# A change to a kernel

A Trainium2 kernel in Tile. Each change is traced through the code before it is run; then its result is given, and at the end why.

## The inputs

From the reference program:

~~~python
kernel_name = 'mk_adj_ffn_d1_adj_256_0109b4'
~~~

The reference program's inputs, by name, type and shape:

~~~text
x: float32 [32, 512, 256]
adj: int32 [512, 512]
L0_gnn_mlp1_w: float32 [256, 512]
L0_gnn_mlp1_b: float32 [512]
L0_gnn_mlp2_w: float32 [512, 256]
L0_gnn_mlp2_b: float32 [256]
L0_gnn_W_fc: float32 [512, 512]
L0_gnn_a_fc: float32 [1024, 1]
L0_gnn_W_hand: float32 [256, 256]
L0_gnn_a_hand: float32 [512, 1]
L0_ffn_W_fx: float32 [256, 512]
L0_ffn_b_fx: float32 [512]
L0_ffn_W_x: float32 [256, 512]
L0_ffn_b_x: float32 [512]
L0_ffn_W_slice: float32 [64, 64]
L0_ffn_b_slice: float32 [64]
L0_ffn_W_q: float32 [64, 64]
L0_ffn_W_k: float32 [64, 64]
L0_ffn_W_v: float32 [64, 64]
L0_ffn_W_out: float32 [512, 256]
L0_ffn_b_out: float32 [256]
L0_ffn_temperature: float32 [1, 8, 1, 1]
~~~

## The kernel

This version passes the check below. Lines that stand in the diff are not repeated here, as marked.

~~~python
from contextlib import ExitStack
import concourse.bass as bass
import concourse.tile as tile
from concourse import mybir
from concourse.masks import make_identity
from concourse._compat import with_exitstack
F32 = mybir.dt.float32
I32 = mybir.dt.int32
# ... lines 9 to 17 stand in the diff
    tc: tile.TileContext,
    x,
    adj,
    mlp1_w,
    mlp1_b,
    mlp2_w,
    mlp2_b,
    W_fc,
    a_fc,
    W_hand,
    a_hand,
    W_fx,
    b_fx,
    W_x,
    b_x,
    W_slice,
    b_slice,
    W_q,
    W_k,
    W_v,
    W_out,
    b_out,
# ... lines 40 to 48 stand in the diff
    HEADS = temperature.shape[1]
    G = W_slice.shape[1]
    C = W_slice.shape[0]
# ... lines 52 to 222 stand in the diff
            nc.vector.tensor_scalar(
                dst[:, t, :D], src[:, t, :], mv[:, t, 0:1], rstd[:, t : t + 1],
                op0=OP.subtract, op1=OP.mult,
            )
    def transpose_features(src, dst):
        for k in range(KD):
            pt = tr_tile([P, N])
            for t in range(NT):
                nc.tensor.transpose(pt[:, ts(t)], src[:, t, ts(k)], ident)
            if k % 2:
                nc.vector.tensor_copy(dst[:, k, :], pt)
            else:
                nc.scalar.copy(dst[:, k, :], pt)
    def elu_elu(parts, m, u):
        (v0, rd0, cols0), (v1, rd1, cols1) = parts
        nc.vector.tensor_scalar(u[:, cols0], v0, rd0, None, op0=OP.mult)
        nc.scalar.activation(u[:, cols1], v1, AF.Copy, scale=rd1)
        nc.vector.tensor_scalar(m, u, 0.0, None, op0=OP.min)
# ... lines 241 to 256 stand in the diff
                nc.tensor.matmul(
# ... lines 258 to 265 stand in the diff
                for k in range(KH):
                    nc.tensor.matmul(
                        pm, o0T[:, k, ts(t)], wfc[:, k, s, :], start=(k == 0), stop=(k == KH - 1)
                    )
                if s:
# ... lines 271 to 296 stand in the diff
                nc.tensor.transpose(
# ... lines 298 to 305 stand in the diff
            )
            nc.vector.scalar_tensor_tensor(
# ... lines 308 to 322 stand in the diff
                for j in range(NT):
                    nc.tensor.matmul(
# ... lines 325 to 345 stand in the diff
                nc.tensor.matmul(
# ... lines 347 to 354 stand in the diff
                nc.tensor.matmul(
                    pm, o2T[:, k, ts(t)], wh[:, k, :], start=(k == 0), stop=(k == KD - 1)
                )
            if t % 2:
# ... lines 359 to 383 stand in the diff
            if i % 2:
# ... lines 385 to 448 stand in the diff
                nc.tensor.matmul(
                    pm, xnT[:, k, ts(t)], weff[:, k, :], start=(k == 0), stop=(k == KD - 1)
                )
# ... lines 452 to 488 stand in the diff
            for p in range(NP):
                nc.tensor.transpose(pt[:, ts(p)], s1[:, p, ts(k)], ident)
# ... lines 491 to 501 stand in the diff
                nc.tensor.matmul(
                    pm[:, p, :], wfx[:, k, ts(p)], s1T[:, k, ts(p)],
                    start=(p == 0 and k == 0), stop=False,
                )
        nc.tensor.matmul(pm, bfx, nrow, start=False, stop=True)
# ... lines 507 to 521 stand in the diff
            for s in range(2):
# ... lines 523 to 551 stand in the diff
            for s in range(2):
                p = 2 * p2 + s
                nc.tensor.matmul(pg[:, s, :], attT[:, p, :], vo[:, p, :], start=True, stop=True)
            for s in range(2):
                p = 2 * p2 + s
# ... lines 557 to 580 stand in the diff
    "L0_gnn_mlp1_w",
    "L0_gnn_mlp1_b",
    "L0_gnn_mlp2_w",
    "L0_gnn_mlp2_b",
    "L0_gnn_W_fc",
    "L0_gnn_a_fc",
    "L0_gnn_W_hand",
    "L0_gnn_a_hand",
    "L0_ffn_W_fx",
    "L0_ffn_b_fx",
    "L0_ffn_W_x",
    "L0_ffn_b_x",
    "L0_ffn_W_slice",
    "L0_ffn_b_slice",
    "L0_ffn_W_q",
    "L0_ffn_W_k",
    "L0_ffn_W_v",
    "L0_ffn_W_out",
    "L0_ffn_b_out",
    "L0_ffn_temperature",
]
_OUTS = [((32, 512, 256), "float32")]
def kernel(**inputs):
    import numpy as _np
    import concourse.bacc as _bacc
    import concourse.tile as _tile
    from concourse import mybir as _mybir
    from concourse.bass_utils import run_bass_kernel_spmd as _run
    nc = _bacc.Bacc("TRN2", target_bir_lowering=False, num_devices=1)
    arrays, args = {}, []
    for name in _INS:
        a = _np.ascontiguousarray(inputs[name])
        arrays[f"in_{name}_dram"] = a
        args.append(
            nc.dram_tensor(
                f"in_{name}_dram", a.shape, _mybir.dt.from_np(a.dtype), kind="ExternalInput"
            ).ap()
        )
    for i, (shape, dtype) in enumerate(_OUTS):
        dt = _mybir.dt.from_np(_np.dtype(dtype))
        args.append(nc.dram_tensor(f"out_{i}_dram", shape, dt, kind="ExternalOutput").ap())
    with _tile.TileContext(nc) as tc:
        adj_ffn_kernel(tc, *args)
    r = _run(nc, [arrays], core_ids=[0])
    got = tuple(r.results[0][f"out_{i}_dram"] for i in range(len(_OUTS)))
    return got[0]
~~~

## The check

Each version is built for the chip and then run in the instruction-level simulator with its race detector on. The run must end, and the outputs must be finite and agree with the reference within bounds. A version can fail by a data race, a semaphore race, a deadlock, NaN or inf, wrong values, a read of memory that it has not written, or a refusal by the build. The simulator fills memory that was never written with NaN and refuses most reads of bytes that still belong to an earlier tile. Tile gives a tile its slot at its first write; tiles of one tag take their slots in the order in which the code first writes them, while other ready work may be reordered; a deadlock over slots is found when the kernel is built.

## Change 1, to the kernel above

~~~diff
--- before.py
+++ after.py
@@ -9,9 +9,196 @@
 AF = mybir.ActivationFunctionType
 OP = mybir.AluOpType
 AX = mybir.AxisListType
+ENGINES = ("tensor", "vector", "scalar", "gpsimd", "sync")
 P = 128
 ALPHA = 0.2
 MASKED = -4.5e16
+class Recorder:
+    SIGNAL = 0.06
+    DRAIN = 0.17
+    KEPT = 1
+    AHEAD = 3
+    def __init__(self, nc):
+        self.nc, self.ops, self.logs, self.age, self.stage = nc, [], {}, -1, 0
+        for engine in ENGINES:
+            setattr(self, engine, _Recording(self, engine))
+    def _region(self, ap):
+        if ap.space == bass.MemoryType.PSUM:
+            return 0, P, 1
+        (pitch, parts), *rest = ap.ap
+        first, start = divmod(ap.offset, pitch)
+        starts, run = [start], 1
+        for step, count in rest:
+            if step == 1:
+                run = count
+            elif step:
+                starts = [s + step * i for s in starts for i in range(count)]
+        bits = 0
+        for s in starts:
+            for w in range(s // 64, (s + run - 1) // 64 + 1):
+                bits |= 1 << w
+        return first, first + parts, bits
+    def take(self, engine, method, args, kwargs):
+        outs, ins = list(args[:1]), [x for x in args[1:] if isinstance(x, bass.AP)]
+        for key, x in kwargs.items():
+            if isinstance(x, bass.AP):
+                (outs if key in ("out", "accum_out") else ins).append(x)
+        op = _Op(engine, method, args, kwargs, self.age, self.stage, len(self.ops))
+        op.cost, op.lag = self._cost(op, outs[0], ins)
+        before = {}
+        for aps, writes in ((ins, False), (outs, True)):
+            for ap in aps:
+                if ap.space == bass.MemoryType.DRAM:
+                    continue
+                lo, hi, bits = self._region(ap)
+                log = self.logs.setdefault(ap.tensor.name, _Log(ap, self.age))
+                op.logs.add(log)
+                kept = []
+                for entry in log.entries:
+                    other, olo, ohi, obits, owrites = entry
+                    if other is op:
+                        kept.append(entry)
+                        continue
+                    if (writes or owrites) and olo < hi and lo < ohi and obits & bits:
+                        before[other.index] = other
+                    if not (writes and lo <= olo and ohi <= hi and not obits & ~bits):
+                        kept.append(entry)
+                kept.append((op, lo, hi, bits, writes))
+                log.entries = kept
+        for other in before.values():
+            other.after.append(op)
+        self.ops.append(op)
+    def _cost(self, op, out, ins):
+        def words(ap):
+            return ap.size() // ap.ap[0][1]
+        n = words(out)
+        if op.method == "dma_start":
+            return 0.1, 2.5 + out.size() * 4 / 180e3
+        if op.engine == "tensor":
+            one = max(n / 1200 + 0.002, 0.109)
+            return (one if op.method == "transpose" else 2 * one), self.DRAIN
+        if op.engine == "scalar":
+            pointers = sum(isinstance(op.kwargs.get(k), bass.AP) for k in ("bias", "scale"))
+            return 0.16 + n / 1200 + 0.09 * pointers + 0.19 * ("accum_out" in op.kwargs), 0.0
+        if op.engine == "vector":
+            n = max([n] + [words(x) for x in ins])
+            single = op.method in ("tensor_copy", "tensor_scalar")
+            fast = single and all(x.space != bass.MemoryType.PSUM for x in ins)
+            pointers = sum(words(x) == 1 for x in ins) if n > 1 else 0
+            return 0.15 + n / (1920 if fast else 960) + 0.065 * pointers, 0.0
+        if n < 16:
+            return 0.1 if op.method == "memset" else 0.7, 0.0
+        return 0.2 + n / (480 if op.method == "tensor_tensor" else 960), 0.0
+    def _schedule(self, ops, key):
+        free, slots, turn = dict.fromkeys(ENGINES, 0.0), {}, {}
+        waiting = {e: [] for e in ENGINES}
+        left, logs, users, until, ages = {}, {}, {}, {}, {}
+        for op in ops:
+            left[op] = 0
+        for op in ops:
+            ages[op.age] = ages.get(op.age, 0) + 1
+            op.ready = 0.0
+            for later in op.after:
+                if later in left:
+                    left[later] += 1
+            for log in op.logs:
+                logs.setdefault(log.name, log)
+                users[log] = users.get(log, 0) + 1
+        for log in logs.values():
+            slots.setdefault(log.tag, [0.0] * log.bufs)
+            turn.setdefault(log.queue, []).append(log)
+        for op in ops:
+            if not left[op]:
+                waiting[op.engine].append(op)
+        oldest = min(ages)
+        def start_of(op):
+            t = op.ready
+            for log in op.logs:
+                if log not in until:
+                    kept = self.KEPT if log.bufs > self.KEPT and op.age > oldest and log.psum else 0
+                    if len(slots[log.tag]) <= kept or turn[log.queue][0] is not log:
+                        return None
+                    t = max(t, min(slots[log.tag]))
+            return t
+        done = []
+        while len(done) < len(ops):
+            best = None
+            for e in ENGINES:
+                can = [
+                    (s, op)
+                    for op in waiting[e]
+                    if op.age <= oldest + self.AHEAD and (s := start_of(op)) is not None
+                ]
+                if not can:
+                    continue
+                t = max(free[e], min(s for s, _ in can))
+                one = min((key(op), op.index, op) for s, op in can if s <= t)
+                best = min(best or (t, *one), (t, *one))
+            if best is None:
+                raise RuntimeError("no operation can start")
+            t, _, _, op = best
+            waiting[op.engine].remove(op)
+            for log in op.logs:
+                if log not in until:
+                    slots[log.tag].remove(min(slots[log.tag]))
+                    turn[log.queue].pop(0)
+                    until[log] = 0.0
+            op.start, op.end = t, t + op.cost + op.lag
+            free[op.engine] = t + op.cost
+            for log in op.logs:
+                users[log] -= 1
+                until[log] = max(until[log], op.end)
+                if not users[log]:
+                    slots[log.tag].append(until[log] + self.SIGNAL)
+            for later in op.after:
+                if later not in left:
+                    continue
+                if later.engine != op.engine:
+                    at = op.end + self.SIGNAL
+                else:
+                    at = t + op.cost if op.engine == "tensor" else op.end
+                later.ready = max(later.ready, at)
+                left[later] -= 1
+                if not left[later]:
+                    waiting[later.engine].append(later)
+            ages[op.age] -= 1
+            while not ages.get(oldest, 1):
+                oldest += 1
+            done.append(op)
+        return done
+    def order(self):
+        work, turns = {}, {}
+        for op in self.ops:
+            stage = op.age, op.stage
+            turns[op] = work.get(stage, 0.0)
+            work[stage] = turns[op] + (op.cost if op.engine == "tensor" else 0.0)
+        for op in self.ops:
+            turns[op] = op.age + op.stage + turns[op] / (work[op.age, op.stage] or 1.0)
+        return self._schedule(self.ops, turns.get)
+    def emit(self):
+        for op in self.order():
+            getattr(getattr(self.nc, op.engine), op.method)(*op.args, **op.kwargs)
+class _Log:
+    def __init__(self, ap, age):
+        tensor = ap.tensor
+        self.name, self.tag, self.bufs = tensor.name, tensor.tag, tensor.tag_meta.bufs
+        self.psum = ap.space == bass.MemoryType.PSUM
+        self.queue = self.tag, age if self.psum else 0
+        self.entries = []
+class _Op:
+    def __init__(self, engine, method, args, kwargs, age, stage, index):
+        self.engine, self.method, self.args, self.kwargs = engine, method, args, kwargs
+        self.age, self.stage, self.index = age, stage, index
+        self.logs, self.after = set(), []
+    def __lt__(self, other):
+        return self.index < other.index
+class _Recording:
+    def __init__(self, recorder, engine):
+        self._recorder, self._engine = recorder, engine
+    def __getattr__(self, method):
+        def take(*args, **kwargs):
+            self._recorder.take(self._engine, method, args, kwargs)
+        return take
 @with_exitstack
 def adj_ffn_kernel(
     ctx: ExitStack,
@@ -40,9 +227,9 @@
     temperature,
     out,
 ):
-    nc = tc.nc
     B, N, D = x.shape
     HID = mlp1_w.shape[1]
+    HH = HID // 2
     NT = N // P
     KD = D // P
     KH = HID // P
@@ -52,171 +239,172 @@
     INNER = HEADS * C
     NP = INNER // P
     assert G == C == 64 and HEADS * G == 512 and N == 512 and HID == 512 and D == 256
-    const = ctx.enter_context(tc.tile_pool(name="const", bufs=1))
-    psum = ctx.enter_context(tc.tile_pool(name="psum", bufs=2, space=bass.MemoryType.PSUM))
+    nc = Recorder(tc.nc)
+    sbuf = ctx.enter_context(tc.tile_pool(name="sbuf", bufs=1))
+    psum = ctx.enter_context(tc.tile_pool(name="psum", bufs=1, space=bass.MemoryType.PSUM))
     def ts(i, n=P):
         return slice(i * n, (i + 1) * n)
+    def new(name, shape, bufs=1, tag=None, dtype=F32):
+        return sbuf.tile(list(shape), dtype, name=name, tag=tag or name, bufs=bufs)
     def mm_tile(shape):
         return psum.tile(shape, F32, tag="mm", name="mm", bufs=5)
     def tr_tile(shape):
         return psum.tile(shape, F32, tag="tr", name="tr", bufs=2)
     def sm_tile(shape):
         return psum.tile(shape, F32, tag="sm", name="sm", bufs=1)
+    def med(name, shape=(P, 4, 256)):
+        return new(name, shape, bufs=2, tag="med")
+    def row(name, shape=(P, 512)):
+        return new(name, shape, bufs=2)
+    def small(name, shape):
+        return new(name, shape, bufs=3)
     def bcast_dram(ap, n):
         return bass.AP(tensor=ap.tensor, offset=ap.offset, ap=[[0, P], [1, n]])
-    xin = ctx.enter_context(tc.tile_pool(name="xin", bufs=3))
     xt = {}
     def load_x(b):
         if b < B:
-            xt[b] = xin.tile([P, NT, D], F32, name="xt")
+            xt[b] = new("xt", [P, NT, D], bufs=2)
             nc.sync.dma_start(xt[b], x[b].rearrange("(t p) d -> p t d", p=P))
+    ident = new("ident", [P, P])
+    nc.gpsimd.memset(ident, 0.0)
+    nc.gpsimd.affine_select(
+        out=ident, in_=ident, compare_op=OP.not_equal, fill=1.0, base=0,
+        pattern=[[-1, P]], channel_multiplier=1,
+    )
     load_x(0)
-    w1 = const.tile([P, KD, HID], F32, name="w1")
+    w1 = new("w1", [P, KD, HID])
     nc.sync.dma_start(w1, mlp1_w.rearrange("(k p) f -> p k f", p=P))
-    b1 = const.tile([P, KH], F32, name="b1")
+    b1 = new("b1", [P, KH])
     nc.scalar.dma_start(b1, mlp1_b.rearrange("(m p) -> p m", p=P))
-    HH = HID // 2
-    wfc = const.tile([P, KH, 2, HH + 1], F32, name="wfc")
+    wfc = new("wfc", [P, KH, 2, HH + 1])
     for s in range(2):
         nc.scalar.dma_start(
             wfc[:, :, s, :HH], W_fc[:, ts(s, HH)].rearrange("(k p) f -> p k f", p=P)
         )
-    w2 = const.tile([P, KH, D], F32, name="w2")
+    w2 = new("w2", [P, KH, D])
     nc.sync.dma_start(w2, mlp2_w.rearrange("(k p) f -> p k f", p=P))
-    b2 = const.tile([P, KD], F32, name="b2")
+    b2 = new("b2", [P, KD])
     nc.scalar.dma_start(b2, mlp2_b.rearrange("(m p) -> p m", p=P))
-    wh = const.tile([P, KD, D + 2], F32, name="wh")
+    wh = new("wh", [P, KD, D + 2])
     nc.sync.dma_start(wh[:, :, :D], W_hand.rearrange("(k p) f -> p k f", p=P))
-    wfx = const.tile([P, KD, INNER], F32, name="wfx")
+    wfx = new("wfx", [P, KD, INNER])
     nc.scalar.dma_start(wfx, W_fx.rearrange("(k p) f -> p k f", p=P))
-    bfx = const.tile([NP, P], F32, name="bfx")
+    bfx = new("bfx", [NP, P])
     nc.scalar.dma_start(bfx, b_fx.rearrange("(p f) -> p f", p=NP))
-    bout = const.tile([P, D], F32, name="bout")
+    bout = new("bout", [P, D])
     nc.sync.dma_start(bout, bcast_dram(b_out, D))
-    ident = const.tile([P, P], F32, name="ident")
-    make_identity(nc, ident)
-    ones = const.tile([P, 1], F32, name="ones")
-    nc.vector.memset(ones, 1.0)
-    neg1 = const.tile([P, 1], F32, name="neg1")
+    neg1 = new("neg1", [P, 1])
     nc.vector.memset(neg1, -1.0)
-    mhalf = const.tile([P, NT], F32, name="mhalf")
+    mhalf = new("mhalf", [P, NT])
     nc.vector.memset(mhalf, -0.5)
-    pick = const.tile([NP, NP, P], F32, name="pick")
-    nc.vector.tensor_copy(pick, ident[:NP, :NP, None].to_broadcast([NP, NP, P]))
-    tokbd = const.tile([P, NP, P], F32, name="tokbd")
+    tokbd = new("tokbd", [P, NP, P])
     nc.gpsimd.memset(tokbd, 0.0)
-    qbd = const.tile([P, NP, P], F32, name="qbd")
+    qbd = new("qbd", [P, NP, P])
     nc.gpsimd.memset(qbd, 0.0)
-    attbd = const.tile([P, NP, P], F32, name="attbd")
+    attbd = new("attbd", [P, NP, P])
     nc.gpsimd.memset(attbd, 0.0)
-    mbias = const.tile([P, NT, N], F32, name="mbias")
-    weff = const.tile([P, KD, INNER], F32, name="weff")
-    beff = const.tile([P, INNER], F32, name="beff")
-    wvo = const.tile([P, NP, D], F32, name="wvo")
-    wqk = const.tile([P, P], F32, name="wqk")
-    with tc.tile_pool(name="setup", bufs=1) as sp:
-        for a, width in ((a_fc, HID), (a_hand, D)):
-            ab = sp.tile([P, 2, HID], F32, tag="ab", name="ab", bufs=2)
-            nc.sync.dma_start(
-                ab[:, :, :width],
-                bass.AP(tensor=a.tensor, offset=a.offset, ap=[[0, P], [width, 2], [1, width]]),
-            )
-            for k in range(width // P):
-                for s in range(2):
-                    scr = sp.tile([P, HID], F32, tag="scr", name="scr", bufs=2)
-                    if width == HID:
-                        w_k, wa = wfc[:, k, :, :HH], wfc[:, k, s, HH : HH + 1]
-                        a_s = ab[:, s, :].rearrange("p (s f) -> p s f", s=2)
-                        scr_k = scr.rearrange("p (s f) -> p s f", s=2)
-                    else:
-                        w_k, wa = wh[:, k, :D], wh[:, k, D + s : D + s + 1]
-                        a_s, scr_k = ab[:, s, :D], scr[:, :D]
-                    nc.vector.scalar_tensor_tensor(
-                        scr_k, w_k, 1.0, a_s, op0=OP.mult, op1=OP.mult, accum_out=wa
-                    )
-        adjt = sp.tile([P, NT, N], I32, name="adjt")
-        nc.sync.dma_start(adjt, adj.rearrange("(t p) j -> p t j", p=P))
-        for t in range(NT):
-            nc.vector.tensor_scalar(mbias[:, t, :], adjt[:, t, :], 0.0, None, op0=OP.is_gt)
-            nc.vector.tensor_scalar(
-                mbias[:, t, :], mbias[:, t, :], -1.0, -MASKED, op0=OP.add, op1=OP.mult
-            )
-        temp = sp.tile([P, HEADS], F32, name="temp")
-        nc.sync.dma_start(temp, bcast_dram(temperature, HEADS))
-        nc.vector.tensor_scalar(temp, temp, 0.1, 5.0, op0=OP.max, op1=OP.min)
-        rtemp = sp.tile([P, HEADS], F32, name="rtemp")
-        nc.vector.reciprocal(rtemp, temp)
-        rtemp_b = rtemp[:, :, None].to_broadcast([P, HEADS, G])
-        ws2 = sp.tile([P, P], F32, name="ws2")
-        nc.vector.memset(ws2, 0.0)
+    mbias = new("mbias", [P, NT, N])
+    weff = new("weff", [P, KD, INNER])
+    beff = new("beff", [P, INNER])
+    wvo = new("wvo", [P, NP, D])
+    wqk = new("wqk", [P, P])
+    for a, width in ((a_fc, HID), (a_hand, D)):
+        ab = med("ab", (P, 2, HID))
+        nc.sync.dma_start(
+            ab[:, :, :width],
+            bass.AP(tensor=a.tensor, offset=a.offset, ap=[[0, P], [width, 2], [1, width]]),
+        )
+        for k in range(width // P):
+            for s in range(2):
+                scr = row("m")
+                if width == HID:
+                    w_k, wa = wfc[:, k, :, :HH], wfc[:, k, s, HH : HH + 1]
+                    a_s = ab[:, s, :].rearrange("p (s f) -> p s f", s=2)
+                    scr_k = scr.rearrange("p (s f) -> p s f", s=2)
+                else:
+                    w_k, wa = wh[:, k, :D], wh[:, k, D + s : D + s + 1]
+                    a_s, scr_k = ab[:, s, :D], scr[:, :D]
+                nc.vector.scalar_tensor_tensor(
+                    scr_k, w_k, 1.0, a_s, op0=OP.mult, op1=OP.mult, accum_out=wa
+                )
+    adjt = new("adjt", [P, NT, N], tag="w", dtype=I32)
+    nc.sync.dma_start(adjt, adj.rearrange("(t p) j -> p t j", p=P))
+    for t in range(NT):
+        nc.vector.tensor_scalar(mbias[:, t, :], adjt[:, t, :], 0.0, None, op0=OP.is_gt)
+        nc.vector.tensor_scalar(
+            mbias[:, t, :], mbias[:, t, :], -1.0, -MASKED, op0=OP.add, op1=OP.mult
+        )
+    temp = new("temp", [P, HEADS])
+    nc.sync.dma_start(temp, bcast_dram(temperature, HEADS))
+    nc.vector.tensor_scalar(temp, temp, 0.1, 5.0, op0=OP.max, op1=OP.min)
+    rtemp = new("rtemp", [P, HEADS])
+    nc.vector.reciprocal(rtemp, temp)
+    rtemp_b = rtemp[:, :, None].to_broadcast([P, HEADS, G])
+    setup = new("setup", [P, 7, P], tag="p2T")
+    free = iter(range(7))
+    def twice(src):
+        t = setup[:, next(free), :]
+        nc.vector.memset(t, 0.0)
         for s in range(2):
-            nc.sync.dma_start(ws2[ts(s, C), ts(s, G)], W_slice)
-        wx = sp.tile([P, KD, INNER], F32, name="wx")
-        nc.sync.dma_start(wx, W_x.rearrange("(k p) f -> p k f", p=P))
-        bxc = sp.tile([P, NP], F32, name="bxc")
-        nc.scalar.dma_start(bxc, b_x.rearrange("(m p) -> p m", p=P))
-        bsl = sp.tile([P, G], F32, name="bsl")
-        nc.scalar.dma_start(bsl, bcast_dram(b_slice, G))
-        for k in range(KD):
-            pt = tr_tile([P, INNER])
-            for p in range(NP):
-                nc.tensor.transpose(pt[:, ts(p)], wx[:, k, ts(p)], ident)
-            wxT = sp.tile([P, INNER], F32, tag="wxT", name="wxT", bufs=2)
-            nc.scalar.copy(wxT, pt)
-            pw = mm_tile([P, INNER])
-            for p in range(NP):
-                nc.tensor.matmul(pw[:, ts(p)], wxT[:, ts(p)], ws2, start=True, stop=True)
-            nc.vector.tensor_tensor(
-                weff[:, k, :].rearrange("p (h g) -> p h g", g=G),
-                pw.rearrange("p (h g) -> p h g", g=G), rtemp_b, op=OP.mult,
-            )
-        pb = mm_tile([P, INNER])
+            nc.sync.dma_start(t[ts(s, C), ts(s, C)], src)
+        return t
+    def twice_transposed(src):
+        pt = tr_tile([P, P])
+        nc.tensor.transpose(pt, twice(src), ident)
+        tT = setup[:, next(free), :]
+        nc.scalar.copy(tT, pt)
+        return tT
+    ws2 = twice(W_slice)
+    wx = new("wx", [P, KD, INNER], tag="med", bufs=2)
+    nc.sync.dma_start(wx, W_x.rearrange("(k p) f -> p k f", p=P))
+    bxc = new("bxc", [P, NP])
+    nc.scalar.dma_start(bxc, b_x.rearrange("(m p) -> p m", p=P))
+    bsl = new("bsl", [P, G])
+    nc.scalar.dma_start(bsl, bcast_dram(b_slice, G))
+    for k in range(KD):
+        pt = tr_tile([P, INNER])
         for p in range(NP):
-            bxb = sp.tile([P, P], F32, tag="bxb", name="bxb", bufs=2)
-            nc.vector.tensor_copy(bxb, bxc[:, p : p + 1].to_broadcast([P, P]))
-            nc.tensor.matmul(pb[:, ts(p)], bxb, ws2, start=True, stop=True)
-        beff3 = beff.rearrange("p (h g) -> p h g", g=G)
+            nc.tensor.transpose(pt[:, ts(p)], wx[:, k, ts(p)], ident)
+        wxT = row("u")
+        nc.scalar.copy(wxT, pt)
+        pw = mm_tile([P, INNER])
+        for p in range(NP):
+            nc.tensor.matmul(pw[:, ts(p)], wxT[:, ts(p)], ws2, start=True, stop=True)
         nc.vector.tensor_tensor(
-            beff3, pb.rearrange("p (h g) -> p h g", g=G),
-            bsl[:, None, :].to_broadcast([P, HEADS, G]), op=OP.add,
+            weff[:, k, :].rearrange("p (h g) -> p h g", g=G),
+            pw.rearrange("p (h g) -> p h g", g=G), rtemp_b, op=OP.mult,
         )
-        nc.vector.tensor_tensor(beff3, beff3, rtemp_b, op=OP.mult)
-        def twice_transposed(name, src):
-            t = sp.tile([P, P], F32, name=name)
-            nc.vector.memset(t, 0.0)
-            for s in range(2):
-                nc.sync.dma_start(t[ts(s, C), ts(s, C)], src)
-            pt = tr_tile([P, P])
-            nc.tensor.transpose(pt, t, ident)
-            tT = sp.tile([P, P], F32, name=name + "T")
-            nc.scalar.copy(tT, pt)
-            return tT
-        wqT = twice_transposed("wq2", W_q)
-        wkT = twice_transposed("wk2", W_k)
-        pw = mm_tile([P, P])
-        nc.tensor.matmul(pw, wqT, wkT, start=True, stop=True)
-        nc.vector.tensor_copy(wqk, pw)
-        wv2T = twice_transposed("wv2", W_v)
-        wo = sp.tile([P, NP, D], F32, name="wo")
-        nc.scalar.dma_start(wo, W_out.rearrange("(k p) f -> p k f", p=P))
-        for p in range(NP):
-            pv = mm_tile([P, D])
-            nc.tensor.matmul(pv, wv2T, wo[:, p, :], start=True, stop=True)
-            nc.vector.tensor_copy(wvo[:, p, :], pv)
-    work = ctx.enter_context(tc.tile_pool(name="work", bufs=1))
-    small = ctx.enter_context(tc.tile_pool(name="small", bufs=3))
-    def big(name, shape=(P, 4, 512)):
-        return work.tile(list(shape), F32, tag="big", name=name, bufs=6)
-    def med(name, shape=(P, 4, 256)):
-        return work.tile(list(shape), F32, tag="med", name=name, bufs=8)
-    def layernorm(src, dst):
-        st = small.tile([P, NT, nc.vector.BN_STATS_DIM], F32, name="st")
-        mv = small.tile([P, NT, nc.vector.BN_AGGR_DIM], F32, name="mv")
+    pb = mm_tile([P, INNER])
+    for p in range(NP):
+        bxb = row("m", (P, P))
+        nc.vector.tensor_copy(bxb, bxc[:, p : p + 1].to_broadcast([P, P]))
+        nc.tensor.matmul(pb[:, ts(p)], bxb, ws2, start=True, stop=True)
+    beff3 = beff.rearrange("p (h g) -> p h g", g=G)
+    nc.vector.tensor_tensor(
+        beff3, pb.rearrange("p (h g) -> p h g", g=G),
+        bsl[:, None, :].to_broadcast([P, HEADS, G]), op=OP.add,
+    )
+    nc.vector.tensor_tensor(beff3, beff3, rtemp_b, op=OP.mult)
+    wqT = twice_transposed(W_q)
+    wkT = twice_transposed(W_k)
+    pw = mm_tile([P, P])
+    nc.tensor.matmul(pw, wqT, wkT, start=True, stop=True)
+    nc.vector.tensor_copy(wqk, pw)
+    wo = new("wo", [P, NP, D], tag="med", bufs=2)
+    nc.scalar.dma_start(wo, W_out.rearrange("(k p) f -> p k f", p=P))
+    wv2T = twice_transposed(W_v)
+    for p in range(NP):
+        pv = mm_tile([P, D])
+        nc.tensor.matmul(pv, wv2T, wo[:, p, :], start=True, stop=True)
+        nc.vector.tensor_copy(wvo[:, p, :], pv)
+    def layernorm(src, dst, name):
+        st = small(name + "_st", [P, NT, tc.nc.vector.BN_STATS_DIM])
+        mv = small(name + "_mv", [P, NT, tc.nc.vector.BN_AGGR_DIM])
         for t in range(NT):
             nc.vector.bn_stats(st[:, t, :], src[:, t, :])
         for t in range(NT):
             nc.vector.bn_aggr(mv[:, t, :], st[:, t, :])
-        rstd = small.tile([P, NT], F32, name="rstd")
+        rstd = small(name + "_rstd", [P, NT])
         nc.gpsimd.tensor_scalar(rstd, mv[:, :, 1], 1e-5, None, op0=OP.add)
         nc.gpsimd.tensor_tensor(rstd, rstd, mhalf, op=OP.pow)
         for t in range(NT):
@@ -241,16 +429,13 @@
         nc.scalar.activation(m, m, AF.Exp)
         nc.scalar.activation(m, m, AF.Exp, bias=neg1)
         nc.vector.scalar_tensor_tensor(u, m, -1.0, u, op0=OP.add, op1=OP.max)
-    o1Ts = {}
     def front(b):
         load_x(b + 1)
-        xn = med("xn")
-        layernorm(xt[b], xn)
-        yield
-        xnT = med("xnT", (P, KD, N))
+        xn = new("xn", [P, NT, D])
+        layernorm(xt[b], xn, "ln1")
+        xnT = new("xnT", [P, KD, N])
         transpose_features(xn, xnT)
-        yield
-        o0T = work.tile([P, KH, N], F32, name="o0T", bufs=1)
+        o0T = new("o0T", [P, KH, N], bufs=2)
         for m in range(KH):
             pm = mm_tile([P, N])
             for k in range(KD):
@@ -258,8 +443,7 @@
                     pm, w1[:, k, ts(m)], xnT[:, k, :], start=(k == 0), stop=(k == KD - 1)
                 )
             nc.scalar.activation(o0T[:, m, :], pm, AF.Relu, bias=b1[:, m : m + 1])
-            yield
-        h = big("h", (P, NT, 2, HH + 1))
+        h = new("h", [P, NT, 2, HH + 1])
         for t in range(NT):
             for s in range(2):
                 pm = mm_tile([P, HH + 1])
@@ -271,26 +455,24 @@
                     nc.vector.tensor_copy(h[:, t, s, :], pm)
                 else:
                     nc.scalar.copy(h[:, t, s, :], pm)
-            yield
         f1, f2 = h[:, :, 0, HH], h[:, :, 1, HH]
-        fm = small.tile([P, 1], F32, name="fm")
+        fm = small("fm", [P, 1])
         nc.vector.tensor_reduce(fm, f2, axis=AX.X, op=OP.max)
         pf = sm_tile([P, P])
         nc.tensor.transpose(pf, fm.to_broadcast([P, P]), ident)
-        f2m = small.tile([P, 1], F32, name="f2m")
+        f2m = small("f2m", [P, 1])
         nc.vector.tensor_reduce(f2m, pf, axis=AX.X, op=OP.max)
-        ex = small.tile([P, 4, NT], F32, name="ex")
+        ex = small("ex", [P, 4, NT])
         beta = 1.0 - ALPHA
-        sc = small.tile([P, NT], F32, name="sc")
+        sc = small("sc", [P, NT])
         nc.vector.tensor_scalar(sc, f1, f2m, None, op0=OP.add)
         nc.vector.tensor_scalar(ex[:, 0], sc, beta, 0.0, op0=OP.mult, op1=OP.min)
         nc.vector.tensor_scalar(ex[:, 1], sc, -beta, 0.0, op0=OP.mult, op1=OP.min)
         nc.vector.tensor_scalar(ex[:, 2], f2, f2m, None, op0=OP.subtract)
         nc.vector.tensor_scalar(ex[:, 3], f2, f2m, ALPHA, op0=OP.subtract, op1=OP.mult)
         nc.scalar.activation(ex, ex, AF.Exp)
-        yield
         nc.vector.memset(f1, 1.0)
-        acb = work.tile([P, 2, N], F32, name="acb", bufs=1)
+        acb = new("acb", [P, 2, N])
         for s in range(2):
             pt = tr_tile([P, N])
             for i in range(NT):
@@ -298,8 +480,7 @@
                     pt[:, ts(i)], ex[:, s, i : i + 1].to_broadcast([P, P]), ident
                 )
             nc.scalar.copy(acb[:, s, :], pt)
-        yield
-        pT = big("pT")
+        pT = new("pT", [P, NT, N])
         for j in range(NT):
             nc.vector.tensor_scalar(
                 pT[:, j, :], acb[:, 1, :], ex[:, 3, j : j + 1], None, op0=OP.mult
@@ -308,15 +489,7 @@
                 pT[:, j, :], acb[:, 0, :], ex[:, 2, j : j + 1], pT[:, j, :],
                 op0=OP.mult, op1=OP.max,
             )
-        yield
-        o1T = big("o1T")
-        o1Ts[b] = o1T
-        late = []
-        def finish(i, u):
-            pt = tr_tile([P, KH, P])
-            for m in range(KH):
-                nc.tensor.transpose(pt[:, m, :], u[:, ts(m)], ident)
-            nc.vector.tensor_tensor(o1T[:, :, ts(i)], pt, o0T[:, :, ts(i)], op=OP.add)
+        o1T = new("o1T", [P, KH, N])
         for i in range(NT):
             pms = [mm_tile([P, HH + 1]), mm_tile([P, HH])]
             for s, pm in enumerate(pms):
@@ -325,21 +498,17 @@
                         pm, pT[:, j, ts(i)], h[:, j, s, : HH + 1 - s],
                         start=(j == 0), stop=(j == NT - 1),
                     )
-            rd = small.tile([P, 1], F32, name="rd")
+            rd = small("rd", [P, 1])
             nc.vector.reciprocal(rd, pms[0][:, HH : HH + 1])
-            u = work.tile([P, HID], F32, tag="u", name="u", bufs=2)
-            m = work.tile([P, HID], F32, tag="m", name="m", bufs=2)
+            u, m = row("u"), row("m")
             elu_elu([(pm[:, :HH], rd, ts(s, HH)) for s, pm in enumerate(pms)], m, u)
-            late.append((i, u))
-            yield
-            if i:
-                finish(*late.pop(0))
-        yield
-        finish(*late.pop(0))
-        yield
-    def back(b):
-        o1T = o1Ts.pop(b)
-        o2T = med("o2T", (P, KD, N))
+            pt = tr_tile([P, KH, P])
+            for m in range(KH):
+                nc.tensor.transpose(pt[:, m, :], u[:, ts(m)], ident)
+            nc.vector.tensor_tensor(o1T[:, :, ts(i)], pt, o0T[:, :, ts(i)], op=OP.add)
+        return o1T
+    def middle(b, o1T):
+        o2T = new("o2T", [P, KD, N])
         for m in range(KD):
             pm = mm_tile([P, N])
             for k in range(KH):
@@ -347,8 +516,7 @@
                     pm, w2[:, k, ts(m)], o1T[:, k, :], start=(k == 0), stop=(k == KH - 1)
                 )
             nc.scalar.activation(o2T[:, m, :], pm, AF.Relu, bias=b2[:, m : m + 1])
-            yield
-        h = work.tile([P, NT, D + 2], F32, name="h2", bufs=1)
+        h = new("h2", [P, NT, D + 2])
         for t in range(NT):
             pm = mm_tile([P, D + 2])
             for k in range(KD):
@@ -359,25 +527,33 @@
                 nc.vector.tensor_copy(h[:, t, :], pm)
             else:
                 nc.scalar.copy(h[:, t, :], pm)
-        f2b = work.tile([P, N], F32, name="f2b", bufs=1)
+        f2b = new("f2b", [P, N])
         pt = tr_tile([P, N])
         for j in range(NT):
             nc.tensor.transpose(pt[:, ts(j)], h[:, j, D + 1 : D + 2].to_broadcast([P, P]), ident)
         nc.scalar.copy(f2b, pt)
-        yield
-        r2 = med("r2")
+        r2 = new("r2", [P, NT, D])
         for t2 in range(NT // 2):
             pt = tr_tile([P, 2, D])
             for s in range(2):
                 for k in range(KD):
                     nc.tensor.transpose(pt[:, s, ts(k)], o2T[:, k, ts(2 * t2 + s)], ident)
             nc.scalar.copy(r2[:, ts(t2, 2), :], pt)
-        yield
-        pT = big("p2T")
-        den = small.tile([P, NT], F32, name="den")
-        nmax = small.tile([P, NT], F32, name="nmax")
-        late = []
-        def turn(i, e):
+        pT = new("p2T", [P, NT, N])
+        den = small("den", [P, NT])
+        nmax = small("nmax", [P, NT])
+        for i in range(NT):
+            e = new("e", [P, N], bufs=2)
+            nc.vector.scalar_tensor_tensor(
+                e, f2b, h[:, i, D : D + 1], mbias[:, i, :], op0=OP.add, op1=OP.add
+            )
+            nc.vector.scalar_tensor_tensor(e, e, ALPHA, e, op0=OP.mult, op1=OP.max)
+            nc.vector.tensor_reduce(
+                nmax[:, i : i + 1], e, axis=AX.X, op=OP.max, negate=True
+            )
+            nc.scalar.activation(
+                e, e, AF.Exp, bias=nmax[:, i : i + 1], accum_out=den[:, i : i + 1]
+            )
             pt = tr_tile([P, NT, P])
             for j in range(NT):
                 nc.tensor.transpose(pt[:, j, :], e[:, ts(j)], ident)
@@ -385,64 +561,37 @@
                 nc.vector.tensor_copy(pT[:, :, ts(i)], pt)
             else:
                 nc.scalar.copy(pT[:, :, ts(i)], pt)
-        for i in range(NT):
-            e = work.tile([P, N], F32, name="e", bufs=2)
-            nc.vector.scalar_tensor_tensor(
-                e, f2b, h[:, i, D : D + 1], mbias[:, i, :], op0=OP.add, op1=OP.add
-            )
-            nc.vector.scalar_tensor_tensor(e, e, ALPHA, e, op0=OP.mult, op1=OP.max)
-            nc.vector.tensor_reduce(
-                nmax[:, i : i + 1], e, axis=AX.X, op=OP.max, negate=True
-            )
-            nc.scalar.activation(
-                e, e, AF.Exp, bias=nmax[:, i : i + 1], accum_out=den[:, i : i + 1]
-            )
-            late.append((i, e))
-            yield
-            if i:
-                turn(*late.pop(0))
-        yield
-        turn(*late.pop(0))
-        rd = small.tile([P, NT], F32, name="rd2")
+        rd = small("rd2", [P, NT])
         nc.vector.reciprocal(rd, den)
-        yield
-        x1 = work.tile([P, NT, D], F32, name="x1", bufs=1)
+        x1 = new("x1", [P, NT, D], bufs=2)
+        nc.sync.dma_start(x1, x[b].rearrange("(t p) d -> p t d", p=P))
         for i2 in range(NT // 2):
             pm = mm_tile([P, 2, D])
             for s in range(2):
                 i = 2 * i2 + s
                 for j in range(NT):
                     nc.tensor.matmul(
-                        pm[:, s, :], pT[:, j, ts(i)], h[:, j, :D], start=(j == 0), stop=(j == NT - 1)
+                        pm[:, s, :], pT[:, j, ts(i)], h[:, j, :D],
+                        start=(j == 0), stop=(j == NT - 1),
                     )
-            u = work.tile([P, 2, D], F32, tag="u", name="u", bufs=2)
-            m = work.tile([P, 2, D], F32, tag="m", name="m", bufs=2)
+            u, m = row("u2", (P, 2, D)), row("m2", (P, 2, D))
             elu_elu(
                 [(pm[:, s, :], rd[:, 2 * i2 + s : 2 * i2 + s + 1], s) for s in range(2)], m, u
             )
             nc.vector.tensor_tensor(u, u, r2[:, ts(i2, 2), :], op=OP.add)
             nc.vector.scalar_tensor_tensor(
-                x1[:, ts(i2, 2), :], u, 0.0, xt[b][:, ts(i2, 2), :], op0=OP.max, op1=OP.add
-            )
-            yield
-        xn = work.tile([P, NT, D + 1], F32, name="xn2", bufs=1)
+                x1[:, ts(i2, 2), :], u, 0.0, x1[:, ts(i2, 2), :], op0=OP.max, op1=OP.add
+            )
+        return x1
+    def back(b, x1):
+        xn = new("xn2", [P, NT, D + 1])
         nc.gpsimd.memset(xn[:, :, D : D + 1], 1.0)
-        layernorm(x1, xn)
-        nc.gpsimd.tensor_tensor(
-            x1, x1, bout[:, None, :].to_broadcast([P, NT, D]), op=OP.add
-        )
-        yield
-        xnT = med("xn2T", (P, KD, N))
+        layernorm(x1, xn, "ln2")
+        nc.gpsimd.tensor_tensor(x1, x1, bout[:, None, :].to_broadcast([P, NT, D]), op=OP.add)
+        xnT = new("xn2T", [P, KD, N])
         transpose_features(xn, xnT)
-        yield
-        w = big("w")
-        wT = big("wT")
-        late = []
-        def turn_w(t):
-            pt = tr_tile([P, NP, P])
-            for p in range(NP):
-                nc.tensor.transpose(pt[:, p, :], w[:, t, ts(p)], ident)
-            nc.scalar.copy(wT[:, :, ts(t)], pt)
+        w = new("w", [P, NT, INNER])
+        wT = new("wT", [P, NP, N])
         for t in range(NT):
             pm = mm_tile([P, INNER])
             for k in range(KD):
@@ -452,37 +601,33 @@
             wt = w[:, t, :]
             w3 = wt.rearrange("p (h g) -> p h g", g=G)
             nc.vector.tensor_tensor(wt, pm, beff, op=OP.add)
-            mx = small.tile([P, HEADS], F32, name="mx")
+            mx = small("mx", [P, HEADS])
             nc.vector.tensor_reduce(mx, w3, axis=AX.X, op=OP.max)
             nc.vector.tensor_tensor(
                 w3, w3, mx[:, :, None].to_broadcast([P, HEADS, G]), op=OP.subtract
             )
             nc.scalar.activation(wt, wt, AF.Exp)
-            rs = small.tile([P, HEADS], F32, name="rs")
+            rs = small("rs", [P, HEADS])
             nc.vector.tensor_reduce(rs, w3, axis=AX.X, op=OP.add)
             nc.vector.reciprocal(rs, rs)
             nc.gpsimd.tensor_tensor(
                 w3, w3, rs[:, :, None].to_broadcast([P, HEADS, G]), op=OP.mult
             )
-            late.append(t)
-            yield
-            if t:
-                turn_w(late.pop(0))
-        yield
-        turn_w(late.pop(0))
-        yield
-        s1 = work.tile([P, NP, D + 1], F32, name="s1", bufs=1)
+            pt = tr_tile([P, NP, P])
+            for p in range(NP):
+                nc.tensor.transpose(pt[:, p, :], w[:, t, ts(p)], ident)
+            nc.scalar.copy(wT[:, :, ts(t)], pt)
+        s1 = new("s1", [P, NP, D + 1])
         for p in range(NP):
             pm = mm_tile([P, D + 1])
             for t in range(NT):
                 nc.tensor.matmul(
                     pm, w[:, t, ts(p)], xn[:, t, :], start=(t == 0), stop=(t == NT - 1)
                 )
-            rn = small.tile([P, 1], F32, name="rn")
+            rn = small("rn", [P, 1])
             nc.vector.tensor_scalar(rn, pm[:, D : D + 1], 1e-5, None, op0=OP.add)
             nc.vector.reciprocal(rn, rn)
             nc.vector.tensor_scalar(s1[:, p, :], pm, rn, None, op0=OP.mult)
-            yield
         s1T = med("s1T", (P, KD, INNER))
         for k in range(KD):
             pt = tr_tile([P, INNER])
@@ -491,11 +636,11 @@
             nc.scalar.copy(s1T[:, k, :], pt)
         pn = sm_tile([NP, P])
         nc.tensor.transpose(pn, s1[:, :, D], ident)
-        nrow = work.tile([NP, NP, P], F32, name="nrow", bufs=1)
+        nrow = new("nrow", [NP, NP, P])
         nc.vector.tensor_tensor(
-            nrow, pick, pn[:, None, :].to_broadcast([NP, NP, P]), op=OP.mult
+            nrow, ident[:NP, :NP, None].to_broadcast([NP, NP, P]),
+            pn[:, None, :].to_broadcast([NP, NP, P]), op=OP.mult,
         )
-        yield
         pm = mm_tile([P, NP, P])
         for p in range(NP):
             for k in range(KD):
@@ -507,15 +652,29 @@
         def diagonal(dst, src):
             nc.vector.tensor_copy(dst(0), src(0))
             nc.scalar.copy(dst(1), src(1))
-        tok = work.tile([P, NP, G], F32, name="tok", bufs=1)
+        tok = new("tok", [P, NP, G])
         diagonal(lambda s: tok[ts(s, C), :, :], lambda s: pm[ts(s, C), :, ts(s, G)])
         for s in range(2):
             nc.gpsimd.tensor_copy(tokbd[ts(s, C), :, ts(s, G)], tok[ts(s, C), :, :])
-        yield
         pq = mm_tile([P, NP, G])
         nc.tensor.matmul(pq, wqk, tok, start=True, stop=True)
         diagonal(lambda s: qbd[ts(s, C), :, ts(s, G)], lambda s: pq[ts(s, C), :, :])
-        yield
+        psc = sm_tile([P, NP, G])
+        for p in range(NP):
+            nc.tensor.matmul(psc[:, p, :], qbd[:, p, :], tok[:, p, :], start=True, stop=True)
+        amax = small("amax", [P, NP])
+        nc.vector.tensor_reduce(amax, psc, axis=AX.X, op=OP.max)
+        sc = new("sc2", [P, NP, G])
+        nc.vector.tensor_tensor(
+            sc, psc, amax[:, :, None].to_broadcast([P, NP, G]), op=OP.subtract
+        )
+        for s in range(2):
+            nc.scalar.activation(
+                attbd[ts(s, G), :, ts(s, G)], sc[ts(s, G), :, :], AF.Exp, scale=C ** -0.5
+            )
+        ra = small("ra", [P, NP])
+        nc.vector.tensor_reduce(ra, attbd, axis=AX.X, op=OP.add)
+        nc.vector.reciprocal(ra, ra)
         vo = med("vo")
         for p2 in range(NP // 2):
             pv = mm_tile([P, 2, D])
@@ -523,29 +682,11 @@
                 p = 2 * p2 + s
                 nc.tensor.matmul(pv[:, s, :], tokbd[:, p, :], wvo[:, p, :], start=True, stop=True)
             nc.scalar.copy(vo[:, ts(p2, 2), :], pv)
-        psc = sm_tile([P, NP, G])
-        for p in range(NP):
-            nc.tensor.matmul(psc[:, p, :], qbd[:, p, :], tok[:, p, :], start=True, stop=True)
-        amax = small.tile([P, NP], F32, name="amax")
-        nc.vector.tensor_reduce(amax, psc, axis=AX.X, op=OP.max)
-        sc = work.tile([P, NP, G], F32, name="sc", bufs=1)
-        nc.vector.tensor_tensor(
-            sc, psc, amax[:, :, None].to_broadcast([P, NP, G]), op=OP.subtract
-        )
-        for s in range(2):
-            nc.scalar.activation(
-                attbd[ts(s, G), :, ts(s, G)], sc[ts(s, G), :, :], AF.Exp, scale=C ** -0.5
-            )
-        ra = small.tile([P, NP], F32, name="ra")
-        nc.vector.tensor_reduce(ra, attbd, axis=AX.X, op=OP.add)
-        nc.vector.reciprocal(ra, ra)
-        yield
         pt = tr_tile([P, NP, P])
         for p in range(NP):
             nc.tensor.transpose(pt[:, p, :], attbd[:, p, :], ident)
-        attT = work.tile([P, NP, P], F32, name="attT", bufs=1)
+        attT = new("attT", [P, NP, P])
         nc.vector.tensor_copy(attT, pt)
-        yield
         gg = med("gg")
         for p2 in range(NP // 2):
             pg = mm_tile([P, 2, D])
@@ -557,24 +698,26 @@
                 nc.scalar.activation(
                     gg[:, p, :], pg[:, s, :], AF.Copy, scale=ra[:, p : p + 1]
                 )
-        yield
-        y = work.tile([P, NT, D], F32, name="y", bufs=2)
         for t2 in range(NT // 2):
             po = mm_tile([P, 2, D])
             for s in range(2):
                 t = 2 * t2 + s
                 for p in range(NP):
                     nc.tensor.matmul(
-                        po[:, s, :], wT[:, p, ts(t)], gg[:, p, :], start=(p == 0), stop=(p == NP - 1)
+                        po[:, s, :], wT[:, p, ts(t)], gg[:, p, :],
+                        start=(p == 0), stop=(p == NP - 1),
                     )
-            nc.vector.tensor_tensor(y[:, ts(t2, 2), :], po, x1[:, ts(t2, 2), :], op=OP.add)
-            yield
-        nc.sync.dma_start(out[b].rearrange("(t p) d -> p t d", p=P), y)
+            nc.vector.tensor_tensor(
+                x1[:, ts(t2, 2), :], po, x1[:, ts(t2, 2), :], op=OP.add
+            )
+        nc.sync.dma_start(out[b].rearrange("(t p) d -> p t d", p=P), x1)
     for b in range(B):
-        for _ in front(b):
-            pass
-        for _ in back(b):
-            pass
+        nc.age, nc.stage = b, 0
+        o1T = front(b)
+        nc.stage = 1
+        back(b, middle(b, o1T))
+    with tc.manual_schedule():
+        nc.emit()
 _INS = [
     "x",
     "adj",
~~~

### Trace

1. Hunks in order.
 - Hunk 1 adds `Recorder`, `_Log`, `_Op` and `_Recording`: calls are stored, ordered by a timing model and emitted later.
 - Hunks 2 and 3 replace `nc` by a recorder, make one SBUF pool and one PSUM pool, build `ident` by hand, drop `pick` and `ones`, and fold setup tiles into tags `med`, `m`, `u`, `w`, `p2T`.
 - The `front` hunks remove yields and late turns; `o0T` gets 2 slots.
 - The `middle` hunks split it off `back`; `x1` is reloaded from `x`; `u2`/`m2` are new.
 - The `back` hunks build `nrow` from `ident`, move `psc` before `vo`, and let `x1` replace `y`.
 - The last hunk sets age and stage per batch and emits under `tc.manual_schedule()`.

2. Space in PSUM: `mm` 5, `tr` 2, `sm` 1, which is 8 banks. The largest tile is [P,512] F32, 2048 bytes, one bank. The PSUM page gives 8 banks of 2 KiB per partition, so it fits exactly.

3. Space in SBUF, bytes per partition.
 - Constants: ident 512, w1 4096, wfc 8224, w2 4096, wh 2064, wfx 4096, bfx 512, bout 1024, three block diagonals 6144, mbias 8192, weff 4096, beff 2048, wvo 4096, wqk 512. Sum 49712.
 - Shared tags: xt 8192, med 8192, m and u 8192, w 8192, p2T 8192. Running sum 90672.
 - Front: xn 4096, xnT 4096, o0T 16384, h 8224, acb 4096, pT 8192, o1T 8192. Sum 143952.
 - Middle: o2T 4096, h2 4128, f2b 2048, r2 4096, e 4096, x1 8192, u2 and m2 8192. Sum 178800.
 - Back: xn2 4112, wT 8192, s1 4112, nrow 2048, tok 1024, sc2 1024, attT 2048. Sum 201360.
 - Triple-buffered statistics and short constants come to about 3000 bytes. The total is near 204400. The Trainium skill's SBUF page leaves about 208 KiB, 212992, so some 8 KiB remain.

4. Does the recorder lose a dependency? `take` puts the first positional, `out` and `accum_out` in `outs`, and other APs in `ins`. For `nc.gpsimd.affine_select(out=ident, in_=ident, ...)` no positional exists, and `outs[0]` is `ident` through the keyword. `bias=neg1` and `scale=rd1` land in `ins`. An entry is dropped only when a new write covers it, and that write was just added to `other.after` because `writes` is true and the regions overlap. Later accesses order against the covering write.

5. Regions: could strided access be missed? Take `f1 = h[:, :, 0, HH]`: the step is 514, count 4, starts 256, 770, 1284, 1798, run 1. The words are 4, 12, 20, 28. The matmul read `h[:, j, 0, :257]` at j=1 covers 514..770, words 8 to 12, so the memset to 1.0 at 770 precedes it. A step of 0 adds nothing, right for a broadcast. `tok[ts(1, C)]` gives first partition 64. For PSUM `_region` returns the whole tile, so all accumulation matmuls of one tile stay in recorded order, including the `start=(p == 0 and k == 0)` group closed by the `bfx` matmul. Region tracking is conservative.

6. Slots: may the emitted order use a tile whose slot is still held? `start_of` refuses a tile unless `slots[log.tag]` is nonempty and it heads its `turn`. A slot returns only when `users[log]` reaches 0, counted over all recorded ops. `op.after` counters fall only on a pick, and `done` is in pick order. Thus emission is topological and releases precede reuse.

7. Can the ordering end in "no operation can start"? Tensor work of batch b+1 may fill `mm` while its destination `h` (1 slot) belongs to batch b. Suppose b is oldest, at `pms`, and b+1 holds 4 banks. `KEPT` leaves 1 for b: `pms[0]` takes it. `pms[1]` has none. Is this stuck? `nc.vector.reciprocal(rd, ...)` and `tensor_scalar(u[:, cols0], v0, rd0, ...)` use only `pms[0]`; after them its users reach 0 and the bank goes to `pms[1]`. No operation reads two `mm` tiles, and no reader of `pms[0]` needs a value from `pms[1]`, so one suffices.

8. `tr` has 2 slots with 1 kept, so a younger batch holds at most one by the same condition. SBUF turns run across all ages, so an older batch always precedes. In `sm` nothing is kept. `pf(b+1)` needs `h(b+1)`, which needs every reader of `h(b)`, later than `pf(b)`. `pn(b+1)` needs `s1(b+1)`, which waits for `pn(b)` to read `s1(b)`. `psc(b+1)` waits for `psc(b)` through `qbd`. If `pn(b+1)` holds `sm` while `psc(b)` wants it, `nrow(b)` needs only an `mm` bank to be released. The cycle does not form.

9. Shared setup tags. `setup` has 7 slices: `ws2` 1, and `W_q`, `W_k`, `W_v` two each, giving 1+2+2+2 = 7, so `next(free)` never runs out. Its bytes, 3584, fit the 8192 slot of `p2T`, and `p2T` of batch 0 waits for the last read of `wv2T`. `adjt` is 4*512 int32, equal to `w`. `med` runs ab, ab, wx, wo, s1T, vo, gg over 2 slots; `gg` needs `s1T` released, whose last matmul precedes it.

10. Who writes the new reads? `x1` is first written by `nc.sync.dma_start(x1, x[b]...)` over all [P,4,256], before the in-place `op1=OP.add`. `bout` is then added and `po` last, so the stored `x1` holds what `y` held. `xn2` column D comes from the memset. `nrow` multiplies `ident` (SBUF) by `pn` (PSUM): one PSUM input, legal on VectorE by the PSUM page. Its value equals the old `pick` product.

11. Identity: zeros, then fill 1.0 where p - i equals 0, giving a diagonal. `attbd` off-diagonals come from the setup memset and only diagonal blocks are rewritten, so `ra` sums 64 real terms. `vo` reads `tokbd`, written earlier in record order; moving `psc` ahead changes no value. The GpSimd additions touch only SBUF.

12. How `tc.manual_schedule()`, `tensor.tag` and `tag_meta` act is not printed; the verdict rests on the printed ordering. The riskiest new access is the younger batch's use of `mm` banks during the paired `pms`, closed by `kept` in `start_of` with the single-tile reader `u[:, cols0]`. No fault was found, so the forecast is a pass.

Verdict before the run: it passes the check (chance of passing: 82 in 100).

### Result

The version passed the check. It also gave the right result on a Trainium2 chip.

## Why change 1 passed

A near version was refused by the build:

~~~text
ValueError: Not enough space for pool "sbuf" with 210.90625 kb per partition, max_allocated=0 in MemoryType.SB. There was 207.8740234375 kb per partition left
  Pool allocated at kernel.py:243
  line 763, in kernel: adj_ffn_kernel(tc, *args)
~~~

From that version to this one:

~~~diff
--- before.py
+++ after.py
@@ -264,5 +264,5 @@
     def load_x(b):
         if b < B:
-            xt[b] = new("xt", [P, NT, D], bufs=3)
+            xt[b] = new("xt", [P, NT, D], bufs=2)
             nc.sync.dma_start(xt[b], x[b].rearrange("(t p) d -> p t d", p=P))
     ident = new("ident", [P, P])
@@ -341,6 +341,8 @@
     nc.vector.reciprocal(rtemp, temp)
     rtemp_b = rtemp[:, :, None].to_broadcast([P, HEADS, G])
+    setup = new("setup", [P, 7, P], tag="p2T")
+    free = iter(range(7))
     def twice(src):
-        t = new("twice", (P, P), bufs=7)
+        t = setup[:, next(free), :]
         nc.vector.memset(t, 0.0)
         for s in range(2):
@@ -350,5 +352,5 @@
         pt = tr_tile([P, P])
         nc.tensor.transpose(pt, twice(src), ident)
-        tT = new("twiceT", (P, P), bufs=7, tag="twice")
+        tT = setup[:, next(free), :]
         nc.scalar.copy(tT, pt)
         return tT
@@ -434,5 +436,5 @@
         xnT = new("xnT", [P, KD, N])
         transpose_features(xn, xnT)
-        o0T = new("o0T", [P, KH, N])
+        o0T = new("o0T", [P, KH, N], bufs=2)
         for m in range(KH):
             pm = mm_tile([P, N])
@@ -488,5 +490,5 @@
                 op0=OP.mult, op1=OP.max,
             )
-        o1T = new("o1T", [P, KH, N], bufs=2)
+        o1T = new("o1T", [P, KH, N])
         for i in range(NT):
             pms = [mm_tile([P, HH + 1]), mm_tile([P, HH])]
@@ -563,4 +565,5 @@
         nc.vector.reciprocal(rd, den)
         x1 = new("x1", [P, NT, D], bufs=2)
+        nc.sync.dma_start(x1, x[b].rearrange("(t p) d -> p t d", p=P))
         for i2 in range(NT // 2):
             pm = mm_tile([P, 2, D])
@@ -578,5 +581,5 @@
             nc.vector.tensor_tensor(u, u, r2[:, ts(i2, 2), :], op=OP.add)
             nc.vector.scalar_tensor_tensor(
-                x1[:, ts(i2, 2), :], u, 0.0, xt[b][:, ts(i2, 2), :], op0=OP.max, op1=OP.add
+                x1[:, ts(i2, 2), :], u, 0.0, x1[:, ts(i2, 2), :], op0=OP.max, op1=OP.add
             )
         return x1
~~~

SBUF space is where the change could most easily have broken. The build message gives the rule: one pool, 207.8740234375 KiB per partition, and the near version asked for 210.90625 KiB, 3.03 KiB too much.

Two edits lower that request. `xt[b] = new("xt", [P, NT, D], bufs=2)` drops one 4096-byte slot. `setup = new("setup", [P, 7, P], tag="p2T")` replaces `t = new("twice", (P, P), bufs=7)`, 3584 bytes, by a loan of the 8192-byte slot that `pT = new("p2T", ...)` needs later. The second slot of `o0T` costs 8192 bytes and the slot taken from `o1T` returns them.

The request is then 203.40625 KiB, 208288 bytes, which leaves 4.47 KiB. By arithmetic (not run), either saving alone would fit: 206.90625 or 207.40625 KiB.

The code keeps the loan correct: `free = iter(range(7))` serves exactly 1+2+2+2 slices, and a tag with one slot makes the `p2T` of batch 0 wait for the last reader of `setup`. With the reload `nc.sync.dma_start(x1, x[b]...)`, the residual add no longer reads `xt`; the reload writes all of `x1` before the add reads it.

The trace in hindsight. The forecast was right; step 3 decided the space question, with a wrong sum. Step 3 is false at "Sum 201360": it leaves out `xnT = new("xn2T", [P, KD, N])`, 4096 bytes, so the subtotal is 205456. "The total is near 204400" should read 208288, since small tiles and padding add 2832. "some 8 KiB remain" should read 4575 bytes under the message's limit of 207.874 KiB; the skill page's figure is about 208. The conclusion survives.

Step 4 rests on a guess that tiles pass `isinstance(x, bass.AP)`, and step 12 on the unprinted `tc.manual_schedule()`. The passing run settles both for this kernel, along with the slot-deadlock doubts of steps 7 and 8.

To carry over. When a change merges pools or adds slots near the SBUF limit, list every distinct tag in the code, multiply its largest padded tile by its slots and add in bytes; one missed 4096-byte tag here made the stated margin nearly twice the true one.
